# A change to a kernel

A Trainium2 kernel in raw Bass. Each change is traced through the code before it is run; then its result is given, and at the end why.

## The inputs

The reference program's inputs, by name, type and shape:

~~~text
x: float32 [16, 112, 512]
ctx_2048: float32 [16, 375, 512]
L0_attn_gamma: float32 [512]
L0_attn_beta: float32 [512]
L0_attn_W1: float32 [128, 512]
L0_attn_b1: float32 [128]
L0_attn_W2: float32 [64, 128]
L0_attn_b2: float32 [64]
L0_attn_W3: float32 [1, 64]
L0_attn_b3: float32 [1]
L0_attn_Wqkv: float32 [192, 512]
L0_attn_bqkv: float32 [192]
L0_attn_Wout: float32 [512, 64]
L0_attn_bout: float32 [512]
L0_xattn_Wq: float32 [512, 512]
L0_xattn_bq: float32 [512]
L0_xattn_Wkv: float32 [512, 1024]
L0_xattn_bkv: float32 [1024]
L0_xattn_Wp: float32 [512, 512]
L0_xattn_bp: float32 [512]
L0_ffn_w1: float32 [1408, 512]
L0_ffn_w2: float32 [1408, 512]
L0_ffn_w3: float32 [512, 1408]
~~~

## The kernel

This version passes the check below. Parts that the changes do not touch are left out, as marked.

~~~python
from contextlib import ExitStack
import numpy as np
import concourse.bass as bass
from concourse import mybir
ALU = mybir.AluOpType
ACT = mybir.ActivationFunctionType
F32 = mybir.dt.float32
BF16 = mybir.dt.bfloat16
FP16 = mybir.dt.float16
U16 = mybir.dt.uint16
X = mybir.AxisListType.X
ds = bass.ds
B, S, D = 16, 112, 512
ROWS = B * S
P = 128
RT = ROWS // P
DC = D // P
F1, F2 = 128, 64
SH, SD = 32, 2
SK = SH * SD
TOP = max(1, int(S * 0.1))
GI = 8
NG = S // GI
# ... lines 24 to 26 left out
KEYS = B * CTX
H, HD = 16, 32
KT = 125
NKT = KEYS // KT
NEXP = 3
MAGIC = 1.5 * 2.0 ** 23
FFN = 1408
MC = FFN // P
class Chain:
    def __init__(self, eng, sem, base=0):
        self.eng, self.sem, self.base, self.n = eng, sem, base, 0
    def link(self, ins, carrier=None):
        self.n += 1
        ins.then_inc(self.sem, 1)
        self.eng.wait_ge(self.sem, self.base + self.n)
        if carrier is not None:
            self.eng.memset(carrier, 0.0)
def rstd_newton(dve, chain, rstd, var, tmp):
    chain.link(dve.tensor_tensor(tmp, var, rstd, ALU.mult))
# ... lines 46 to 56 stand in the diff
        def pb(name, shape, dt=F32):
            return ctx.enter_context(nc.psum_tensor("p1_" + name, shape, dt))
        def sem(name):
            return ctx.enter_context(nc.semaphore("p1_" + name))
        xa = sb("xa", [S, B * D])
        w1 = sb("w1", [P, DC, F1])
        wqkv = sb("wqkv", [P, DC, 3 * SK])
        gamma, beta = sb("gamma", [P, DC]), sb("beta", [P, DC])
# ... lines 65 to 75 stand in the diff
        stats = sb("stats", [S, B * 6])
        mv = sb("mv", [S, B, 2])
        var, mean, rstd, tmp = (sb(n, [S, B]) for n in ("var", "mean", "rstd", "tmp"))
# ... lines 79 to 82 left out
        qkv = sb("qkv", [S, 2, 3 * SK])
# ... lines 84 to 91 stand in the diff
        wait_col = sb("wait_col", [S, 1])
        rest, rest2 = sb("rest", [S, S]), sb("rest2", [S, S])
        mask = sb("mask", [S, S], BF16)
# ... lines 95 to 100 left out
        ao = sb("ao", [S, P])
# ... lines 102 to 108 stand in the diff
        s_in = sem("s_in")
        s_w3z, s_w3g, s_aoz, s_stat, s_sqrt = sem("s_w3z"), sem("s_w3g"), sem("s_aoz"), sem("s_stat"), sem("s_sqrt")
        s_pc, s_prep, s_start = sem("s_pc"), sem("s_prep"), sem("s_start")
        s_xn, s_xT, s_xnT, s_hq, s_hb, s_hn, s_kvp = (sem(n) for n in ("s_xn", "s_xT", "s_xnT", "s_hq", "s_hb", "s_hn", "s_kvp"))
        s_pairv, s_paira, s_mm1, s_u, s_mm2 = (sem(n) for n in ("s_pairv", "s_paira", "s_mm1", "s_u", "s_mm2"))
# ... lines 114 to 121 stand in the diff
            (wqkv[:], a["WqkvT"].rearrange("(c p) f -> p c f", p=P)),
            (gamma[:], a["gamma"]),
            (beta[:], a["beta"]),
            (b1[:], a["b1"].rearrange("(p a) -> p a", a=1)),
# ... lines 126 to 134 stand in the diff
        def schedule(eng_steps, pair_step, last=None):
            for g in range(NG):
                pair_step(g)
                for at, step in eng_steps:
                    if at == g:
# ... lines 140 to 145 stand in the diff
                for half in range(2):
# ... lines 147 to 151 left out
        def _(sp):
            for out, src in loads:
                sp.dma_start(out, src).then_inc(s_in, 16)
            sp.wait_ge(s_w3z, 2)
# ... lines 156 to 166 stand in the diff
            dve.memset(w3g[:], 0.0).then_inc(s_w3z, 1)
            dve.sem_inc(s_mask, 1)
            dve.memset(ao[:], 0.0).then_inc(s_aoz, 1)
# ... lines 170 to 177 stand in the diff
            dve.wait_ge(s_stat, B)
            for b in range(B):
                dve.bn_aggr(mv[:, b, :], stats[:, 6 * b:6 * b + 6]).then_inc(s_stat, 1)
            dve.wait_ge(s_stat, 2 * B)
# ... lines 182 to 191 left out
            def project(b, par):
# ... lines 193 to 198 left out
                c.link(dve.tensor_tensor(kvr[:, 0, :], kv, kvp[:, par, 0, :], ALU.subtract))
                c.link(dve.tensor_copy(kvp[:, par, 1, :], kvr[:, 0, :]))
# ... lines 201 to 207 stand in the diff
                c.link(dve.max(best[:, 8:16], rest[:]))
                c.link(dve.memset(best[:, TOP:16], FLOOR), wait_col[:])
                c.link(dve.match_replace(rest2[:], best[:, 8:16], rest[:], FLOOR))
                dve.tensor_scalar(mask[:], rest2[:], FLOOR, None, ALU.is_equal).then_inc(s_mask, 1)
# ... lines 212 to 241 left out
            def run(b, par, post, prep):
# ... lines 243 to 253 left out
                else:
                    def pairs(g):
                        if g == 0:
                            dve.wait_ge(s_hn, b + 1)
# ... lines 258 to 264 stand in the diff
                    schedule(steps, pairs)
# ... lines 266 to 277 left out
        def _(act):
# ... lines 279 to 299 left out
            def run(b, par, post, prep):
# ... lines 301 to 305 left out
                if isinstance(b, int) and b == B:
                    for _, step in steps:
                        step()
                    return
# ... lines 310 to 316 stand in the diff
                def relus(g):
                    if g == 0:
                        act.wait_ge(s_hn, b + 1)
                        act.wait_ge(s_hb, b + 1)
                        for ahead in range(AHEAD):
                            pairs(ahead)
# ... lines 323 to 331 stand in the diff
            act.wait_ge(s_in, LOADED)
# ... lines 333 to 336 left out
        def _(pe):
# ... lines 338 to 346 left out
            def hqkv(b):
# ... lines 348 to 352 left out
                for c in range(DC):
                    ins = pe.matmul(ps_hq[0:S, 256:256 + 3 * SK], xnT[:, c, :], wqkv[:, c, :],
# ... lines 355 to 369 stand in the diff
            def gather(par, lo, signal):
# ... lines 371 to 386 left out
            def run(b, par, post, prep):
# ... lines 388 to 398 left out
                def layer2(g):
                    pe.wait_ge(s_pairv, NG * b + g + 1)
                    pe.wait_ge(s_paira, NG * b + g + 1)
                    if g >= 2 or not isinstance(b, int) or b > 0:
                        pe.wait_ge(s_u, NG * b + g - 1)
                    half = GI // 2 * S
                    for side in range(2):
# ... lines 406 to 417 stand in the diff
def layer_norm_rows(dve, c, y, stats, mv, mean, rstd, var, tmp, s_var, s_sqrt, sqrts):
# ... lines 419 to 422 left out
    dve.tensor_scalar(var[:], mv[:, :, 1], EPS, None, ALU.add).then_inc(s_var, 1)
    dve.wait_ge(s_var, sqrts)
# ... lines 425 to 431 stand in the diff
        def pb(name, shape, dt=F32):
# ... lines 433 to 442 stand in the diff
        qf, qn = sb("qf", [P, H, HD]), sb("qn", [P, H, HD])
        qi = sb("qi", [P, 2, D], BF16)
        am, rq = sb("am", [P, H]), sb("rq", [P, H])
# ... lines 446 to 467 stand in the diff
            sp.dma_start(qT_dram.rearrange("(c p) n -> p c n", p=P), qT[:]).then_inc(s["st"], 16)
# ... lines 469 to 475 stand in the diff
                    .then_inc(s["o"], 1)
            def queries(t):
                pe.wait_ge(s["tT"], t + 1)
# ... lines 479 to 501 left out
        def _(act):
            act.wait_ge(s["var"], 1)
            act.activation(tmp[:], var[:], ACT.Sqrt).then_inc(s["sqrt"], 1)
            for t in range(RT + 2):
# ... lines 506 to 509 left out
                if t >= 2:
                    u = t - 2
                    act.wait_ge(s["i"], u + 1)
                    act.activation(qT[:, :, u * P:(u + 1) * P], ps_i[:, u % 2, 0:D].rearrange("p (c n) -> p c n", c=DC),
                                   ACT.Copy).then_inc(s["qT"], 1)
# ... lines 515 to 521 stand in the diff
                dve.tensor_tensor(y[:, t, :], y[:, t, :], bout[:], ALU.add).then_inc(s["y"], 1)
# ... lines 523 to 529 left out
            for t in range(RT):
# ... lines 531 to 537 left out
                c.link(dve.tensor_scalar(rq[:], rq[:], SCALE, None, ALU.mult))
                c.link(dve.tensor_tensor(qn[:], qf[:], rq[:].unsqueeze(2).broadcast_to([P, H, HD]), ALU.mult))
# ... lines 540 to 546 stand in the diff
        def pb(name, shape, dt=F32):
            return ctx.enter_context(nc.psum_tensor("p3_" + name, shape, dt))
        def sem(name):
# ... lines 550 to 558 stand in the diff
        kd = sb("kd", [KT, R, D])
        kd2 = sb("kd2", [KT, 2, D])
        kd3 = sb("kd3", [KT, 2, D])
        part = sb("part", [KT, R, 3, D], BF16)
        kTs = sb("kTs", [P, 2, DC * 3, CH], BF16)
        vf = sb("vf", [KT, R, D])
# ... lines 565 to 580 stand in the diff
        LAG = 3
        def steps(eng, step):
# ... lines 583 to 593 left out
        def has(j, lag):
            return not (isinstance(j, int) and (j < lag or j - lag >= NKT))
# ... lines 596 to 603 stand in the diff
            def store_v(ch, half):
                for sub in range(2):
                    sp.wait_ge(s["vf"], 2 * ch + sub + 1)
# ... lines 607 to 634 left out
        def _(pool):
            def step(j, r):
                if has(j, 0):
                    pool.wait_ge(s["h"], j + 1)
                    later(pool, s["m"], j - 1)
                    later(pool, s["r3"], j - 1)
                    pool.tensor_tensor(kd2[:, r % 2, :], kd[:, r, :], part[:, r, 0, :], ALU.subtract)\
                        .then_inc(s["r2"], 1)
                if has(j, 1):
                    pool.wait_ge(s["m"], j)
                    pool.wait_ge(s["r2"], j)
                    later(pool, s["l"], j - 2)
                    pool.tensor_tensor(kd3[:, (r - 1) % 2, :], kd2[:, (r - 1) % 2, :], part[:, (r - 1) % R, 1, :],
                                       ALU.subtract).then_inc(s["r3"], 1)
            steps(pool, step)
            pool.wait_ge(s["vmax"], NKT)
# ... lines 651 to 657 stand in the diff
                    pe.wait_ge(s_ctx[half], 16 * (j // R + 1) if isinstance(j, int) else 16 * (quotient[0] + 1))
                    for w, (ps, done, used) in enumerate(((ps_k, s["k"], s["kf"]), (ps_v, s["v"], s["vf"]))):
                        later(pe, used, j - 1)
                        for c in range(DC):
                            ins = pe.matmul(ps[:, r % 2, :], ctxT[:, half, c, sub * KT:(sub + 1) * KT],
                                            wkv[:, c, w * D:(w + 1) * D], start=(c == 0), stop=(c == DC - 1))
                        ins.then_inc(done, 1)
                if has(j, LAG):
                    o = (r - LAG) % R
                    pe.wait_ge(s["l"], j - LAG + 1)
                    later(pe, s["ev"], j - LAG)
                    for c in range(DC):
                        for n in range(3):
                            ins = pe.transpose(ps_T[:, (c * 3 + n) // 8, (c * 3 + n) % 8, 0:KT],
                                               part[:, o, n, c * P:(c + 1) * P], identb[0:KT, 0:KT])
                    ins.then_inc(s["T"], 1)
# ... lines 674 to 683 left out
        def _(act):
            def step(j, r):
                if has(j, 0):
                    act.wait_ge(s["kd"], j + 1)
                    later(act, s["T"], j - R + 1)
                    act.activation(part[:, r, 0, :], kd[:, r, :], ACT.Copy).then_inc(s["h"], 1)
                if has(j, 1):
                    act.wait_ge(s["r2"], j)
                    act.activation(part[:, (r - 1) % R, 1, :], kd2[:, (r - 1) % 2, :], ACT.Copy).then_inc(s["m"], 1)
                if has(j, 2):
                    act.wait_ge(s["r3"], j - 1)
                    act.activation(part[:, (r - 2) % R, 2, :], kd3[:, (r - 2) % 2, :], ACT.Copy).then_inc(s["l"], 1)
                if has(j, LAG):
                    o = (r - LAG) % R
                    act.wait_ge(s["T"], j - LAG + 1)
                    if not (isinstance(j, int) and j - LAG < R):
                        if isinstance(j, int):
                            act.wait_ge(s_kst[o // 2], 16 * DC * ((j - LAG) // R))
                        else:
                            act.wait_ge(s_kst[o // 2], 16 * DC * (quotient[0] if r >= LAG else quotient[0] - 1))
                    for b, n in ((0, 8), (1, 4)):
                        ins = act.activation(kTs[:, o // 2, b * 8:b * 8 + n, (o % 2) * KT:(o % 2 + 1) * KT],
                                             ps_T[:, b, 0:n, 0:KT], ACT.Copy)
                    ins.then_inc(s["ev"], 1)
# ... lines 708 to 716 left out
            for j in range(NKT, NKT + LAG):
                step(j, j % R)
# ... lines 719 to 725 stand in the diff
                c = Chain(dve, s["chain"], LINKS * j)
                dve.wait_ge(s["k"], j + 1)
                dve.tensor_tensor(kf[:].rearrange("p h d -> p (h d)"), ps_k[:, r % 2, :], bk[:], ALU.add)\
                   .then_inc(s["kf"], 1)
# ... lines 730 to 732 left out
                dve.tensor_tensor(vf[:, r, :], ps_v[:, r % 2, :], bv[:], ALU.add).then_inc(s["vf"], 1)
# ... lines 734 to 741 left out
                dve.tensor_tensor(vmax[0:KT, :], vmax[0:KT, :], vf[:, r, :], ALU.max).then_inc(s["vmax"], 1)
# ... lines 743 to 753 left out
            c = Chain(dve, s["chain2"])
# ... lines 755 to 761 stand in the diff
        def pb(name, shape, dt=F32):
            return ctx.enter_context(nc.psum_tensor("p4_" + name, shape, dt))
        def sem(name):
            return ctx.enter_context(nc.semaphore("p4_" + name))
        SG = 6
        GW = KEYS // SG
        MW = GW // 2
        NB = 6
        TB = NKT // NB
# ... lines 771 to 775 left out
        vf, vn = sb("vf", [KT, NKT * HD]), sb("vn", [KT, NKT * HD])
        nsq = sb("nsq", [P, H * RT])
# ... lines 778 to 780 left out
        top = sb("top", [P, 2, SG])
        mx, bias = sb("mx", [P, 2]), sb("bias", [P, 2])
# ... lines 783 to 800 stand in the diff
                for part in range(3):
                    sp.dma_start(kT[part * HD:(part + 1) * HD, hp, :], kT_dram[part, ds(h * HD, HD), :])\
                      .then_inc(s_kq[hp], 16)
# ... lines 804 to 806 left out
                sp.sem_inc(s["free"], 1)
                sp.dma_start(vf[:].rearrange("p (j d) -> p j d", d=HD), vd[:, :, ds(h * HD, HD)]).then_inc(s["vf"], 16)
# ... lines 809 to 814 stand in the diff
        def is_first(n):
            return isinstance(n, int) and n == 0
        def heads(eng, first, step, finish):
            first()
# ... lines 819 to 827 stand in the diff
            with eng.Fori(0, H // 2 - 1) as k:
# ... lines 829 to 834 left out
        def _(pool):
# ... lines 836 to 844 left out
                pool.sem_inc(s["round"], 1)
                pool.tensor_scalar(vh[:, hp, :], vn[:], MAGIC, MAGIC, ALU.add, ALU.subtract).then_inc(s["vr"], 1)
            values(0, 0)
            values(1, 1)
            with pool.Fori(1, H // 2) as k:
                for hp in range(2):
                    values(2 * k + hp, hp)
# ... lines 852 to 858 stand in the diff
                later(pe, s["copy"], SG * n + g - 1)
# ... lines 860 to 863 left out
            def turn(n, i, t, hp, k):
# ... lines 865 to 877 left out
            def step(n, t, par, hp, k, last=False):
                if isinstance(t, int) and t == RT - 1:
                    nxt = (0, 1 - hp, k + hp)
                else:
                    nxt = (t + 1, hp, k)
                before = (t - 1, hp, k) if not (isinstance(t, int) and t == 0) else (RT - 1, 1 - hp, k + hp - 1)
                for g in range(SG):
                    if g == SG - 1 and isinstance(t, int) and t == 0:
                        pe.wait_ge(s["vr"], 2 * k + hp + 1)
                        later(pe, s["norm"], 2 * k + hp)
                    if not last:
                        products(n + 1, g, *nxt)
                    for lag, work in ((ATTEND, attend), (TURN, turn)):
                        if g >= lag:
                            work(n, g - lag, t, hp, k)
                        elif not is_first(n):
                            work(n - 1, g - lag + NB, *before)
# ... lines 895 to 905 left out
        def _(act):
            act.preload_act_table(ACT.Exp)
            act.wait_ge(s["nsq"], 1)
            def evac(n, i):
                act.wait_ge(s["T"], NB * n + i + 1)
                act.wait_ge(s["pv"], NB * n + i + 1)
                act.activation(et[:, i, :], ps_t[:, i % 2, :].bitcast(U16), ACT.Copy).then_inc(s["eva"], 1)
            def step(n, t, par, hp, k, last=False):
# ... lines 914 to 921 stand in the diff
                    if part == NEXP - 1:
                        evac(n, 1)
                    elif not is_first(n):
                        evac(n - 1, 2 * part + 3)
# ... lines 926 to 930 left out
        def _(dve):
            dve.tensor_scalar(nsq[:], sq[:].rearrange("p h t -> p (h t)"), -1.0, None, ALU.mult).then_inc(s["nsq"], 1)
# ... lines 933 to 942 left out
                dve.tensor_reduce(mx[:, par:par + 1], top[:, par, :], X, ALU.max).then_inc(s["top"], 1)
# ... lines 944 to 949 left out
                dve.tensor_copy(et[:, i, :], ps_t[:, i % 2, :].bitcast(U16)).then_inc(s["evd"], 1)
# ... lines 951 to 960 left out
            def step(n, t, par, hp, k, last=False):
                for g in range(SG):
                    if g >= COPY and (g - COPY) % 2 == 0:
                        evac(n, g - COPY)
                    if g < COPY and (g - COPY) % 2 == 0 and not is_first(n):
                        evac(n - 1, g - COPY + NB)
                    if not last:
                        copies(n + 1, g, 1 - par)
                if not last:
                    biases(n + 1, 1 - par)
                if isinstance(t, int) and t == 0 and not is_first(n):
                    normalise(2 * k + hp - 1, 1 - hp)
# ... lines 973 to 979 left out
                normalise(H - 1, 1)
# ... lines 981 to 987 stand in the diff
        def pb(name, shape, dt=F32):
# ... lines 989 to 1015 stand in the diff
            for i in range(3):
                pool.wait_ge(s["mass"], i + 1)
                pool.partition_all_reduce(total[:, i:i + 1], mass[:, i:i + 1], P, bass.bass_isa.ReduceOp.add)\
# ... lines 1019 to 1025 stand in the diff
                    for c in range(DC):
                        ins = pe.transpose(ps_t[:, t % 2, c, :], xo[:, t, c * P:(c + 1) * P], ident[:])
# ... lines 1028 to 1036 left out
            for t in range(RT):
# ... lines 1038 to 1042 left out
                ins.then_inc(s["xt"], 1)
# ... lines 1044 to 1050 stand in the diff
            act.wait_ge(s["var"], 1)
            act.activation(tmp[:], var[:], ACT.Sqrt).then_inc(s["sqrt"], 1)
            for t in range(RT + 1):
# ... lines 1054 to 1056 left out
                if t >= 1:
                    u = t - 1
                    act.wait_ge(s["xr"], u + 1)
                    act.activation(xl[:, :, u * P:(u + 1) * P], rest[:, u % 2, :, :], ACT.Copy, scale=1.0 / LOW)\
                       .then_inc(s["xl"], 1)
# ... lines 1062 to 1087 stand in the diff
                dve.wait_ge(s["y"], t + 1)
# ... lines 1089 to 1094 left out
            for t in range(RT):
                dve.wait_ge(s["xh"], t + 1)
# ... lines 1097 to 1103 stand in the diff
    with ExitStack() as ctx:
        def sb(name, shape, dt=F32):
            return ctx.enter_context(nc.sbuf_tensor("p6_" + name, shape, dt))
        def pb(name, shape, dt=F32):
            return ctx.enter_context(nc.psum_tensor("p6_" + name, shape, dt))
# ... lines 1109 to 1115 stand in the diff
        s = {n: sem("s_" + n) for n in "u sig hid hh rest hl o y var sqrt n out chain".split()}
# ... lines 1117 to 1236 left out
def decoder(nc, a, out):
    x1_dram = nc.dram_tensor("x1_rows", (ROWS, D), F32, kind="Internal").ap()
    qT_dram = nc.dram_tensor("q_ints_T", (D, ROWS), BF16, kind="Internal").ap()
    kT_dram = nc.dram_tensor("k_parts_T", (3, D, KEYS), BF16, kind="Internal").ap()
    v_dram = nc.dram_tensor("v_rows", (KEYS, D), F32, kind="Internal").ap()
    with ExitStack() as ctx:
# ... lines 1243 to 1259 stand in the diff
    import concourse.bacc as _bacc
# ... lines 1261 to 1265 left out
    at = _np.arange(S)
# ... lines 1267 to 1287 left out
~~~

## The check

Each version is built for the chip and then run in the instruction-level simulator with its race detector on. The run must end, and the outputs must be finite and agree with the reference within bounds. A version can fail by a data race, a semaphore race, a deadlock, NaN or inf, wrong values, a read of memory that it has not written, or a refusal by the build. The simulator fills memory that was never written with NaN and refuses most reads of bytes that still belong to an earlier tile. The race detector takes semaphore waits and drains, with what follows from them, as order. Queue order serves between TensorE's matmuls and transposes, except in the row-tile case below; on another engine it does not order a compute instruction's write after an earlier compute instruction's read, whatever the distance. It also counts as data races, when nothing orders them, two engines on one PSUM bank and 32-partition quadrant, reads included; two matmuls from different row tiles of one tiling mode into one bank and quadrant; and two Pool instructions in which different Q7 cores both read or both write the same 16 partitions, the cores being counted from each operand's start partition. A wait on an engine's compute instruction covers its earlier compute instructions. Most reads of SBUF or PSUM bytes last written under another tensor's name are refused, padding included.

## Change 1, to the kernel above

~~~diff
--- before.py
+++ after.py
@@ -46,11 +46,12 @@
     chain.link(dve.tensor_tensor(tmp, tmp, rstd, ALU.mult))
     chain.link(dve.tensor_scalar(tmp, tmp, -0.5, 1.5, ALU.mult, ALU.add))
     chain.link(dve.tensor_tensor(rstd, rstd, tmp, ALU.mult))
-def sparse_attention(nc, a, aoT):
+def sparse_attention(nc, a, aoT, ident, identb, ahead):
     POSTL = 18
     PREPL = 5
     RING = NG // 2
-    SIDES = 2 * NG
+    QUAD = 32
+    HALF = S // 2
     with ExitStack() as ctx:
         def sb(name, shape, dt=F32):
             return ctx.enter_context(nc.sbuf_tensor("p1_" + name, shape, dt))
@@ -65,11 +66,9 @@
         b1, b2 = sb("b1", [P, 1]), sb("b2", [P, 1])
         w2 = sb("w2", [F1, F2])
         w3 = sb("w3", [P, 2])
-        w3g = sb("w3g", [P, NG * (SIDES + 2)])
-        b3 = sb("b3", [SIDES, 1])
+        w3g = sb("w3g", [P, RING * (QUAD + 2)])
+        b3 = sb("b3", [2 * QUAD, 1])
         bqkv = sb("bqkv", [S, 3 * SK])
-        ident = sb("ident", [P, P])
-        identb = sb("identb", [S, S], BF16)
         tri = sb("tri", [S, S], BF16)
         offdiag = sb("offdiag", [S, S])
         rank = sb("rank", [S, TOP, S], BF16)
@@ -84,8 +83,8 @@
         kvp = sb("kvp", [S, 2, 3, 2 * SK], BF16)
         kvr = sb("kvr", [S, 2, 2 * SK])
         pair = sb("pair", [F1, RING, GI * S])
-        u = sb("u", [P, 2, GI // 2 * S])
-        sims = sb("sims", [SIDES, GI // 2 * S])
+        u = sb("u", [P, RING, GI // 2 * S])
+        sims = sb("sims", [2 * QUAD, GI // 2 * S])
         simr = sb("simr", [S, S])
         sim = sb("sim", [S, S])
         best = sb("best", [S, 16])
@@ -102,7 +101,7 @@
         ps_xT = pb("ps_xT", [P, DC, P])
         ps_hq = pb("ps_hq", [P, 512])
         ps_u = pb("ps_u", [P, 2, 512])
-        ps_sim = pb("ps_sim", [SIDES, 512])
+        ps_sim = pb("ps_sim", [2 * QUAD, 512])
         ps_one = pb("ps_one", [P, 512])
         ps_g = pb("ps_g", [S, 2, 512])
         NH1 = 512 // SK
@@ -114,8 +113,8 @@
         s_sims, s_sim, s_mask, s_mT, s_mTs, s_cum, s_oh = (sem(n) for n in ("s_sims", "s_sim", "s_mask", "s_mT", "s_mTs", "s_cum", "s_oh"))
         s_gk, s_sc, s_ex, s_gv, s_ao, s_aoT, s_aoTs = (sem(n) for n in ("s_gk", "s_sc", "s_ex", "s_gv", "s_ao", "s_aoT", "s_aoTs"))
         AHEAD = 2
-        V, T, A = (3, 5, 7, 10, 11, 0, 13), (3, 5, 7, 9, 11, 0, 3), (9, 12, 2, 4)
-        DV = 7
+        V, T, A = (4, 6, 8, 11, 13, 0, 13), (3, 5, 6, 9, 13, 0, 2), (9, 13, 1, 5)
+        DV = 5
         loads = [
             (xa[:].rearrange("s (b d) -> s b d", b=B), a["x"].rearrange("b s d -> s b d")),
             (w1[:], a["W1T"].rearrange("(c p) f -> p c f", p=P)),
@@ -126,9 +125,9 @@
             (b2[0:F2], a["b2"].rearrange("(p a) -> p a", a=1)),
             (b2[F2:P], a["b2"].rearrange("(p a) -> p a", a=1)),
             (w2[:], a["W2T"]),
-            (b3[:], a["b3"].rearrange("(p a) -> p a", a=1).broadcast_to([SIDES, 1])),
+            (b3[:], a["b3"].rearrange("(p a) -> p a", a=1).broadcast_to([2 * QUAD, 1])),
             (bqkv[:], a["bqkv"].rearrange("(p a) -> p a", p=1).broadcast_to([S, 3 * SK])),
-            (ident[:], a["ident"]), (identb[:], a["identb"][0:S, 0:S]), (tri[:], a["tri"]),
+            (ident[:], a["ident"]), (identb[:], a["identb"]), (tri[:], a["tri"]),
             (offdiag[:], a["offdiag"]), (rank[:], a["rank"]),
         ]
         LOADED = 16 * len(loads) + 32
@@ -140,6 +139,8 @@
                         step()
             if last:
                 last()
+        def row(g, r):
+            return HALF * (g % 2) + GI * (g // 2) + r
         def batches(eng, run):
             run(0, 0, post=False, prep=True)
             with eng.Fori(0, (B - 2) // 2) as k:
@@ -156,11 +157,15 @@
             w3col = a["W3"].rearrange("a f -> f a")
             sp.dma_start(w3[0:F2, 0:1], w3col).then_inc(s_in, 16)
             sp.dma_start(w3[F2:P, 1:2], w3col).then_inc(s_in, 16)
+            for inputs in ahead:
+                fetch(sp, inputs)
             with sp.Fori(0, B) as b:
                 sp.wait_ge(s_sims, b + 1)
                 sp.wait_ge(s_mask, b + 1)
-                sp.dma_start(simr[:], sims[:].rearrange("m (r j) -> m r j", j=S)).then_inc(s_sim, 16)
-            sp.wait_ge(s_sim, 16 * B)
+                for odd in range(2):
+                    sp.dma_start(simr[odd * HALF:(odd + 1) * HALF, :],
+                                 sims[odd * QUAD:odd * QUAD + NG, :].rearrange("m (r j) -> m r j", j=S)).then_inc(s_sim, 16)
+            sp.wait_ge(s_sim, 32 * B)
         @block.vector
         def _(dve):
             dve.memset(w3[:], 0.0).then_inc(s_w3z, 1)
@@ -170,8 +175,8 @@
             dve.wait_ge(s_in, LOADED)
             dve.wait_ge(s_aoz, 1)
             dve.wait_ge(s_w3z, 2)
-            dve.tensor_copy(w3g[:].rearrange("p (g c) -> p g c", g=NG)[:, :, 0:2],
-                            w3[:].unsqueeze(1).broadcast_to([P, NG, 2])).then_inc(s_w3g, 1)
+            dve.tensor_copy(w3g[:].rearrange("p (m c) -> p m c", m=RING)[:, :, 0:2],
+                            w3[:].unsqueeze(1).broadcast_to([P, RING, 2])).then_inc(s_w3g, 1)
             start = Chain(dve, s_start)
             with dve.Fori(0, B) as b:
                 dve.bn_stats(stats[:, ds(b * 6, 6)], xa[:, ds(b * D, D)]).then_inc(s_stat, 1)
@@ -201,7 +206,7 @@
                 c.link(dve.tensor_tensor(kvr[:, 1, :], kvr[:, 0, :], kvp[:, par, 1, :], ALU.subtract))
                 dve.tensor_copy(kvp[:, par, 2, :], kvr[:, 1, :]).then_inc(s_kvp, 1)
             def topk(b, c):
-                dve.wait_ge(s_sim, 16 * (b + 1))
+                dve.wait_ge(s_sim, 32 * (b + 1))
                 c.link(dve.tensor_tensor(sim[:], simr[:], offdiag[:], ALU.mult), wait_col[:])
                 c.link(dve.max(best[:, 0:8], sim[:]), wait_col[:])
                 c.link(dve.match_replace(rest[:], best[:, 0:8], sim[:], FLOOR), wait_col[:])
@@ -258,7 +263,7 @@
                             dve.wait_ge(s_hb, b + 1)
                         later(dve, s_mm1, NG * b + g - RING + 1)
                         for r in range(DV):
-                            i = GI * g + r
+                            i = row(g, r)
                             ins = dve.tensor_scalar(pair[:, g % RING, r * S:(r + 1) * S], hn[:, par, :],
                                                     hb[:, par, i:i + 1], 0.0, ALU.add, ALU.max)
                         ins.then_inc(s_pairv, 1)
@@ -310,7 +315,7 @@
                 def pairs(g):
                     later(act, s_mm1, NG * b + g - RING + 1)
                     for r in range(DV, GI):
-                        i = GI * g + r
+                        i = row(g, r)
                         ins = act.activation(pair[:, g % RING, r * S:(r + 1) * S], hn[:, par, :], ACT.Relu,
                                              bias=hb[:, par, i:i + 1])
                     ins.then_inc(s_paira, 1)
@@ -323,9 +328,8 @@
                     if g + AHEAD < NG:
                         pairs(g + AHEAD)
                     act.wait_ge(s_mm1, NG * b + g + 1)
-                    if g >= 2 or not isinstance(b, int) or b > 0:
-                        act.wait_ge(s_mm2, NG * b + g - 1)
-                    act.activation(u[:, g % 2, :], ps_u[:, g % 2, 0:GI // 2 * S], ACT.Relu,
+                    later(act, s_mm2, NG * b + g - RING + 1)
+                    act.activation(u[:, g % RING, :], ps_u[:, g % 2, 0:GI // 2 * S], ACT.Relu,
                                    bias=b2[:, 0:1]).then_inc(s_u, 1)
                 schedule(steps, relus)
             act.sem_inc(s_aoTs, 1)
@@ -355,15 +359,17 @@
                                     start=(c == 0), stop=(c == DC - 1))
                 ins.then_inc(s_hq, 1)
             def layer3(b, g):
-                pe.wait_ge(s_u, NG * b + g + 1)
+                if g % 2 == 0:
+                    pe.wait_ge(s_u, NG * b + g + 2)
                 if g == 0 and (not isinstance(b, int) or b > 0):
                     pe.wait_ge(s_sims, b)
-                pe.matmul(ps_sim[:, 0:GI // 2 * S], w3g[:, g * SIDES:(g + 1) * SIDES], u[:, g % 2, :],
-                          start=(g == 0), stop=(g == NG - 1)).then_inc(s_mm2, 1)
+                at = g % 2 * QUAD
+                pe.matmul(ps_sim[at:at + QUAD, 0:GI // 2 * S], w3g[:, g // 2 * QUAD:(g // 2 + 1) * QUAD],
+                          u[:, g % RING, :], start=(g < 2), stop=(g >= NG - 2)).then_inc(s_mm2, 1)
             def mask_back(b):
                 pe.wait_ge(s_mask, b + 2)
                 pe.wait_ge(s_aoTs, b + 1)
-                pe.transpose(ps_one[:].bitcast(BF16)[0:S, 0:S], mask[:], identb[:]).then_inc(s_mT, 1)
+                pe.transpose(ps_one[:].bitcast(BF16)[0:S, 0:S], mask[:], identb[0:S, 0:S]).then_inc(s_mT, 1)
             def count(b):
                 pe.wait_ge(s_mTs, b + 1)
                 pe.matmul(ps_one[0:S, 0:S], tri[:], maskT[:], start=True, stop=True).then_inc(s_cum, 1)
@@ -406,12 +412,20 @@
                         ins = pe.matmul(ps_u[side * F2:(side + 1) * F2, g % 2, 0:half], w2[:],
                                         pair[:, g % RING, side * half:(side + 1) * half], start=True, stop=True)
                     ins.then_inc(s_mm1, 1)
-                    if g >= 1:
-                        layer3(b, g - 1)
-                schedule(steps, layer2, last=lambda: layer3(b, NG - 1))
+                    if g >= 2 and g % 2 == 0:
+                        layer3_pair(g - 2)
+                def layer3_pair(g):
+                    layer3(b, g)
+                    layer3(b, g + 1)
+                schedule(steps, layer2, last=lambda: layer3_pair(NG - 2))
             transpose_x(0)
             hqkv(0)
             batches(pe, run)
+def fetch(sp, inputs):
+    for out, src in inputs[1]:
+        sp.dma_start(out, src).then_inc(inputs[2], 16)
+def row_of(vector, rows):
+    return vector.rearrange("(o n) -> o n", o=1).broadcast_to([rows, vector.shape[0]])
 def later(eng, sem, value):
     if not isinstance(value, int) or value > 0:
         eng.wait_ge(sem, value)
@@ -425,7 +439,15 @@
     dve.wait_ge(s_sqrt, sqrts)
     c.link(dve.reciprocal(rstd[:], tmp[:]))
     rstd_newton(dve, c, rstd[:], var[:], tmp[:])
-def project_queries(nc, a, aoT, sq, x1_dram, qT_dram):
+def query_inputs(nc, ctx, a):
+    y, wout, wq, bout, bq = (ctx.enter_context(nc.sbuf_tensor("p2_" + n, shape, F32)) for n, shape in (
+        ("y", [P, RT, D]), ("wout", [SK, D]), ("wq", [P, DC, D]), ("bout", [P, D]), ("bq", [P, D])))
+    return (y, wout, wq, bout, bq), [
+        (y[:], a["x"].rearrange("b s d -> (b s) d").rearrange("(t p) d -> p t d", p=P)),
+        (wout[:], a["WoutT"]), (wq[:], a["Wq"].rearrange("(c p) n -> p c n", p=P)),
+        (bout[:], row_of(a["bout"], P)), (bq[:], row_of(a["bq"], P)),
+    ], ctx.enter_context(nc.semaphore("p2_s_in"))
+def project_queries(nc, a, inputs, aoT, sq, ident, identb, x1_dram, qT_dram):
     with ExitStack() as ctx:
         def sb(name, shape, dt=F32):
             return ctx.enter_context(nc.sbuf_tensor("p2_" + name, shape, dt))
@@ -433,10 +455,7 @@
             return ctx.enter_context(nc.psum_tensor("p2_" + name, shape, dt))
         def sem(name):
             return ctx.enter_context(nc.semaphore("p2_" + name))
-        y = sb("y", [P, RT, D])
-        wout, wq = sb("wout", [SK, D]), sb("wq", [P, DC, D])
-        bout, bq = sb("bout", [P, D]), sb("bq", [P, D])
-        ident, identb = sb("ident", [P, P]), sb("identb", [P, P], BF16)
+        (y, wout, wq, bout, bq), loads, s_in = inputs
         stats, mv = sb("stats", [P, RT, 6]), sb("mv", [P, RT, 2])
         mean, rstd, var, tmp = (sb(n, [P, RT]) for n in ("mean", "rstd", "var", "tmp"))
         yT = sb("yT", [P, 2, DC, P])
@@ -446,22 +465,13 @@
         qT = sb("qT", [P, DC, ROWS], BF16)
         ps_o, ps_t, ps_q = pb("ps_o", [P, 2, D]), pb("ps_t", [P, 2, DC, P]), pb("ps_q", [P, 2, D])
         ps_i = pb("ps_i", [P, 2, 2 * D], BF16)
-        names = "in o y var sqrt x1 c t tT q qi i qT st"
+        names = "o y var sqrt x1 c t tT q qi i qT st"
         s = {n: sem("s_" + n) for n in names.split()}
-        loads = [
-            (y[:], a["x"].rearrange("b s d -> (b s) d").rearrange("(t p) d -> p t d", p=P)),
-            (wout[:], a["WoutT"]), (wq[:], a["Wq"].rearrange("(c p) n -> p c n", p=P)),
-            (bout[:], a["bout"].rearrange("(o n) -> o n", o=1).broadcast_to([P, D])),
-            (bq[:], a["bq"].rearrange("(o n) -> o n", o=1).broadcast_to([P, D])),
-            (ident[:], a["ident"]), (identb[:], a["identb"]),
-        ]
         LOADED = 16 * len(loads)
         SCALE = float(1.0 / np.sqrt(HD))
         block = ctx.enter_context(nc.Block())
         @block.sync
         def _(sp):
-            for out, src in loads:
-                sp.dma_start(out, src).then_inc(s["in"], 16)
             sp.wait_ge(s["x1"], RT)
             sp.dma_start(x1_dram.rearrange("(t p) d -> p t d", p=P), y[:]).then_inc(s["st"], 16)
             sp.wait_ge(s["qT"], RT)
@@ -469,7 +479,7 @@
             sp.wait_ge(s["st"], 32)
         @block.tensor
         def _(pe):
-            pe.wait_ge(s["in"], LOADED)
+            pe.wait_ge(s_in, LOADED)
             for t in range(RT):
                 later(pe, s["y"], t - 1)
                 pe.matmul(ps_o[:, t % 2, :], aoT[:, t * P:(t + 1) * P], wout[:], start=True, stop=True)\
@@ -515,7 +525,7 @@
         @block.vector
         def _(dve):
             c = Chain(dve, sem("s_chain"))
-            dve.wait_ge(s["in"], LOADED)
+            dve.wait_ge(s_in, LOADED)
             for t in range(RT):
                 dve.wait_ge(s["o"], t + 1)
                 c.link(dve.scalar_tensor_tensor(y[:, t, :], y[:, t, :], 2.0, ps_o[:, t % 2, :], ALU.mult, ALU.add))
@@ -540,7 +550,14 @@
                 later(dve, s["i"], t - 1)
                 dve.tensor_scalar(qi[:, t % 2, :], qn[:].rearrange("p h d -> p (h d)"), MAGIC, MAGIC,
                                   ALU.add, ALU.subtract).then_inc(s["qi"], 1)
-def project_keys(nc, a, svr, rv, kT_dram, v_dram):
+def key_inputs(nc, ctx, a):
+    wkv, bk, bv = (ctx.enter_context(nc.sbuf_tensor("p3_" + n, shape, F32)) for n, shape in (
+        ("wkv", [P, DC, 2 * D]), ("bk", [KT, D]), ("bv", [KT, D])))
+    return (wkv, bk, bv), [
+        (wkv[:], a["Wkv"].rearrange("(c p) n -> p c n", p=P)),
+        (bk[:], row_of(a["bkv"][0:D], KT)), (bv[:], row_of(a["bkv"][D:2 * D], KT)),
+    ], ctx.enter_context(nc.semaphore("p3_s_in"))
+def project_keys(nc, a, inputs, svr, rv, identb, kT_dram, v_dram):
     with ExitStack() as ctx:
         def sb(name, shape, dt=F32):
             return ctx.enter_context(nc.sbuf_tensor("p3_" + name, shape, dt))
@@ -550,9 +567,7 @@
             return ctx.enter_context(nc.semaphore("p3_" + name))
         R = 4
         CH = 2 * KT
-        wkv = sb("wkv", [P, DC, 2 * D])
-        bk, bv = sb("bk", [KT, D]), sb("bv", [KT, D])
-        identb = sb("identb", [P, P], BF16)
+        (wkv, bk, bv), loads, s_in = inputs
         ctxT = sb("ctxT", [P, 2, DC, CH])
         kf, kn = sb("kf", [KT, H, HD]), sb("kn", [KT, H, HD])
         am, sk, rk = sb("am", [KT, H]), sb("sk", [KT, H]), sb("rk", [KT, H])
@@ -565,16 +580,10 @@
         vmax, vall = sb("vmax", [P, D]), sb("vall", [P, D])
         ps_k, ps_v = pb("ps_k", [KT, 2, D]), pb("ps_v", [KT, 2, D])
         ps_T = pb("ps_T", [P, 2, 16, P], BF16)
-        s = {n: sem("s_" + n) for n in ("in ctx k v kf vf kd h m l r2 r3 T ev kst chain vmax vmz vr chain2").split()}
+        s = {n: sem("s_" + n) for n in ("ctx k v kf vf kd h m l r2 r3 T ev kst chain vmax vmz vr chain2").split()}
         s_ctx = [s["ctx"], sem("s_ctx1")]
         s_kst = [s["kst"], sem("s_kst1")]
         s_vst = [sem(f"s_vst_{i}") for i in range(R)]
-        loads = [
-            (wkv[:], a["Wkv"].rearrange("(c p) n -> p c n", p=P)),
-            (bk[:], a["bkv"][0:D].rearrange("(o n) -> o n", o=1).broadcast_to([KT, D])),
-            (bv[:], a["bkv"][D:2 * D].rearrange("(o n) -> o n", o=1).broadcast_to([KT, D])),
-            (identb[:], a["identb"]),
-        ]
         LOADED = 16 * len(loads)
         NCH = NKT // 2
         ctxT_d = a["ctxT"].rearrange("(c p) n -> p c n", p=P)
@@ -596,8 +605,6 @@
         block = ctx.enter_context(nc.Block())
         @block.sync
         def _(sp):
-            for out, src in loads:
-                sp.dma_start(out, src).then_inc(s["in"], 16)
             def load(ch, half):
                 later(sp, s["v"], 2 * (ch - 1))
                 sp.dma_start(ctxT[:, half, :, :], ctxT_d[:, :, ds(ch * CH, CH)]).then_inc(s_ctx[half], 16)
@@ -651,7 +658,7 @@
             pool.partition_all_reduce(vall[:], vmax[:], P, bass.bass_isa.ReduceOp.max).then_inc(s["vr"], 1)
         @block.tensor
         def _(pe):
-            pe.wait_ge(s["in"], LOADED)
+            pe.wait_ge(s_in, LOADED)
             def step(j, r):
                 if has(j, 0):
                     half, sub = r // 2, r % 2
@@ -719,7 +726,7 @@
         @block.vector
         def _(dve):
             dve.memset(vmax[:], 0.0).then_inc(s["vmz"], 1)
-            dve.wait_ge(s["in"], LOADED)
+            dve.wait_ge(s_in, LOADED)
             dve.wait_ge(s["vmz"], 1)
             LINKS = 6
             def tile(j, r):
@@ -755,7 +762,7 @@
             dve.wait_ge(s["vr"], 1)
             c.link(dve.tensor_scalar(svr[:], vall[:], 1.0 / 127.0, 1e-8, ALU.mult, ALU.max))
             c.link(dve.reciprocal(rv[:], svr[:]))
-def cross_attention(nc, a, sq, svr, rv, xo, qT_dram, kT_dram, v_dram):
+def cross_attention(nc, sq, svr, rv, xo, identb, ahead, qT_dram, kT_dram, v_dram):
     with ExitStack() as ctx:
         def sb(name, shape, dt=F32):
             return ctx.enter_context(nc.sbuf_tensor("p4_" + name, shape, dt))
@@ -783,18 +790,17 @@
         sums = sb("sums", [P, 2, RT * NEXP])
         den, rden = sb("den", [P, RT]), sb("rden", [P, RT])
         on = sb("on", [P, RT, HD])
-        identb = sb("identb", [P, P], BF16)
         ps_s = pb("ps_s", [P, 2, 2, 512])
         ps_t = pb("ps_t", [KT, 2, TB * P], BF16)
         ps_o = pb("ps_o", [P, 2, 512])
-        s = {n: sem("s_" + n) for n in "id turn nsq qk copy top bias exp T evd eva pv chain norm vf vn vr free round".split()}
+        s = {n: sem("s_" + n) for n in "nsq qk copy top bias exp T evd eva pv chain norm vf vn vr free round".split()}
         s_kq = [sem("s_kq0"), sem("s_kq1")]
         ND = 6
+        FEW = 4
         TURN, COPY, ATTEND = 3, 4, 6
         block = ctx.enter_context(nc.Block())
         @block.sync
         def _(sp):
-            sp.dma_start(identb[:], a["identb"]).then_inc(s["id"], 16)
             def load(h, hp):
                 if not isinstance(h, int) or h >= 2:
                     sp.wait_ge(s["qk"], SG * RT * (h - 1))
@@ -809,6 +815,7 @@
             vd = v_dram.rearrange("(j p) d -> p j d", p=KT)
             load(0, 0)
             load(1, 1)
+            fetch(sp, ahead)
             with sp.Fori(1, H // 2) as k:
                 for hp in range(2):
                     load(2 * k + hp, hp)
@@ -819,9 +826,9 @@
             step(0, 0, 0, 0, 0)
             def head(k, hp, last):
                 base = RT * (2 * k + hp)
-                with eng.Fori(0, (RT - 2) // 2) as m:
-                    for half in range(2):
-                        step(base + 2 * m + 1 + half, 2 * m + 1 + half, 1 - half, hp, k)
+                with eng.Fori(0, (RT - 2) // FEW) as m:
+                    for i in range(FEW):
+                        step(base + FEW * m + 1 + i, FEW * m + 1 + i, (1 + i) % 2, hp, k)
                 step(base + RT - 1, RT - 1, 1, hp, k, last=last)
                 if not last:
                     step(base + RT, 0, 0, 1 - hp, k + hp)
@@ -852,7 +859,6 @@
         @block.tensor
         def _(pe):
             pe.sem_inc(s["pv"], NB)
-            pe.wait_ge(s["id"], 16)
             def products(n, g, t, hp, k):
                 if g == 0 and isinstance(t, int) and t == 0:
                     pe.wait_ge(s_kq[hp], 16 * ND * (k + 1))
@@ -914,8 +920,7 @@
                 for part in range(NEXP):
                     if part == 0:
                         act.wait_ge(s["bias"], n + 1)
-                    later(act, s["T"], NB * (n - 1) + (part + 1) * NB // NEXP)
-                    act.sem_inc(s["turn"], 1)
+                        act.sem_inc(s["free"], 1)
                     act.activation(e[:, part * EP:(part + 1) * EP], sc[:, par, part * EP:(part + 1) * EP], ACT.Exp,
                                    bias=bias[:, par:par + 1], scale=sq[:].rearrange("p h t -> p (h t)")[:, ds(n, 1)],
                                    accum_out=sums[:, hp, ds(t * NEXP + part, 1)]).then_inc(s["exp"], 1)
@@ -981,7 +986,16 @@
             dve.memset(den[:], 1.0).then_inc(s["norm"], 1)
             heads(dve, first, step, finish)
 LOW = 2.0 ** -12
-def output_projection(nc, a, xo, y, t1, t2, t3, xh, xl, x1_dram):
+def weight_sources(a):
+    return [a[n].rearrange("(c p) n -> p c n", p=P) for n in ("w1T", "w2T", "w3T")]
+def projection_inputs(nc, ctx, a):
+    wp, bp, raw = (ctx.enter_context(nc.sbuf_tensor("p5_" + n, shape, F32)) for n, shape in (
+        ("wp", [P, DC, D]), ("bp", [P, D]), ("raw", [P, DC * FFN])))
+    return (wp, bp, raw), [
+        (wp[:], a["Wp"].rearrange("(c p) n -> p c n", p=P)), (bp[:], row_of(a["bp"], P)),
+        (raw[:].rearrange("p (c n) -> p c n", c=DC), weight_sources(a)[0]),
+    ], ctx.enter_context(nc.semaphore("p5_s_in"))
+def output_projection(nc, a, inputs, ident, xo, y, t1, t2, t3, xh, xl, x1_dram):
     with ExitStack() as ctx:
         def sb(name, shape, dt=F32):
             return ctx.enter_context(nc.sbuf_tensor("p5_" + name, shape, dt))
@@ -989,27 +1003,22 @@
             return ctx.enter_context(nc.psum_tensor("p5_" + name, shape, dt))
         def sem(name):
             return ctx.enter_context(nc.semaphore("p5_" + name))
-        wp, bp = sb("wp", [P, DC, D]), sb("bp", [P, D])
-        ident = sb("ident", [P, P])
-        raw = sb("raw", [P, DC * FFN])
+        (wp, bp, raw), loads, s_in = inputs
         mass, total, thr = sb("mass", [P, 3]), sb("total", [P, 3]), sb("thr", [P, 2, 3])
         stats, mv = sb("stats", [P, RT, 6]), sb("mv", [P, RT, 2])
         mean, rstd, var, tmp = (sb(n, [P, RT]) for n in ("mean", "rstd", "var", "tmp"))
         yT = sb("yT", [P, 2, DC, P])
         rest = sb("rest", [P, 2, DC, P])
         ps_t, ps_o = pb("ps_t", [P, 2, DC, P]), pb("ps_o", [P, 2, D])
-        s = {n: sem("s_" + n) for n in "in raw x t tT o y var sqrt n xt xh xr xl mass total tern chain".split()}
-        WD = [a["w1T"].rearrange("(c p) n -> p c n", p=P), a["w2T"].rearrange("(c p) n -> p c n", p=P),
-              a["w3T"].rearrange("(c p) n -> p c n", p=P)]
+        s = {n: sem("s_" + n) for n in "raw x t tT o y var sqrt n xt xh xr xl mass total tern low chain".split()}
         block = ctx.enter_context(nc.Block())
         @block.sync
         def _(sp):
-            sp.dma_start(wp[:], a["Wp"].rearrange("(c p) n -> p c n", p=P)).then_inc(s["in"], 16)
-            sp.dma_start(bp[:], a["bp"].rearrange("(o n) -> o n", o=1).broadcast_to([P, D])).then_inc(s["in"], 16)
-            sp.dma_start(ident[:], a["ident"]).then_inc(s["in"], 16)
             sp.dma_start(y[:], x1_dram.rearrange("(t p) d -> p t d", p=P)).then_inc(s["x"], 16)
-            for i, w in enumerate(WD):
-                later(sp, s["tern"], i)
+            for i in (1, 2):
+                w = weight_sources(a)[i]
+                sp.wait_ge(s["mass"], i)
+                sp.wait_ge(s["tern"], i)
                 sp.dma_start(raw[:].rearrange("p (c n) -> p c n", c=w.shape[1]), w).then_inc(s["raw"], 16)
         @block.gpsimd
         def _(pool):
@@ -1019,7 +1028,7 @@
                     .then_inc(s["total"], 1)
         @block.tensor
         def _(pe):
-            pe.wait_ge(s["in"], 48)
+            pe.wait_ge(s_in, 16 * len(loads))
             for t in range(RT + 1):
                 if t < RT:
                     later(pe, s["tT"], t - 1)
@@ -1044,7 +1053,22 @@
         @block.scalar
         def _(act):
             act.preload_act_table(ACT.Sqrt)
+            def weigh(i):
+                if i == 0:
+                    act.wait_ge(s_in, 16 * len(loads))
+                else:
+                    act.wait_ge(s["raw"], 16 * i)
+                act.activation((t1, t2, t3)[i][:, 0, :], raw[:], ACT.Abs, accum_out=mass[:, i:i + 1]).then_inc(s["mass"], 1)
+            def low(i):
+                act.wait_ge(s["tern"], i + 1)
+                t = (t1, t2, t3)[i]
+                act.activation(t[:, 1, :], t[:, 0, :], ACT.Copy, scale=LOW).then_inc(s["low"], 1)
+            weigh(0)
             for t in range(RT):
+                if t in (4, 7):
+                    weigh(t // 3)
+                if t in (5, 8, 12):
+                    low(t // 4 - 1)
                 act.wait_ge(s["t"], t + 1)
                 later(act, s["o"], t - 1)
                 act.activation(yT[:, t % 2, :, :], ps_t[:, t % 2, :, :], ACT.Copy).then_inc(s["tT"], 1)
@@ -1062,26 +1086,19 @@
         @block.vector
         def _(dve):
             c = Chain(dve, s["chain"])
-            def weigh(i):
-                dve.wait_ge(s["raw"], 16 * (i + 1))
-                dve.tensor_reduce(mass[:, i:i + 1], raw[:], X, ALU.add, apply_absolute_value=True)\
-                   .then_inc(s["mass"], 1)
             def ternary(i):
                 dve.wait_ge(s["total"], i + 1)
                 c.link(dve.tensor_scalar(thr[:, 0, i:i + 1], total[:, i:i + 1], 0.5 / (D * FFN), 0.5e-8, ALU.mult, ALU.add))
                 c.link(dve.tensor_scalar(thr[:, 1, i:i + 1], thr[:, 0, i:i + 1], -1.0, None, ALU.mult))
                 hi, lo = (t1, t2, t3)[i][:, 0, :], (t1, t2, t3)[i][:, 1, :]
                 c.link(dve.tensor_scalar(lo, raw[:], thr[:, 1, i:i + 1], None, ALU.is_lt))
-                c.link(dve.scalar_tensor_tensor(hi, raw[:], thr[:, 0, i:i + 1], lo, ALU.is_gt, ALU.subtract))
-                dve.tensor_scalar(lo, hi, LOW, None, ALU.mult).then_inc(s["tern"], 1)
-            weigh(0)
-            dve.wait_ge(s["in"], 48)
+                dve.scalar_tensor_tensor(hi, raw[:], thr[:, 0, i:i + 1], lo, ALU.is_gt, ALU.subtract)\
+                   .then_inc(s["tern"], 1)
+            dve.wait_ge(s_in, 16 * len(loads))
             dve.wait_ge(s["x"], 16)
             for t in range(RT):
-                if t in (3, 7, 11):
+                if t in (2, 5, 9):
                     ternary(t // 4)
-                if t in (5, 9):
-                    weigh(t // 4)
                 dve.wait_ge(s["o"], t + 1)
                 c.link(dve.tensor_tensor(y[:, t, :], y[:, t, :], ps_o[:, t % 2, :], ALU.add))
                 dve.tensor_tensor(y[:, t, :], y[:, t, :], bp[:], ALU.add).then_inc(s["y"], 1)
@@ -1097,7 +1114,7 @@
                 later(dve, s["xl"], t - 1)
                 dve.tensor_tensor(rest[:, t % 2, :, :], ps_t[:, t % 2, :, :], xh[:, :, t * P:(t + 1) * P], ALU.subtract)\
                    .then_inc(s["xr"], 1)
-def feed_forward(nc, y, t1, t2, t3, xh, xl, out):
+def feed_forward(nc, room, y, t1, t2, t3, xh, xl, out):
     CT = 2
     CR = CT * P
     NC = RT // CT
@@ -1109,7 +1126,8 @@
         def sem(name):
             return ctx.enter_context(nc.semaphore("p6_" + name))
         sig, hid, rest = sb("sig", [P, 2, CR]), sb("hid", [P, 2, CR]), sb("rest", [P, 2, CR])
-        hh, hl = sb("hh", [P, 2, MC, CR], FP16), sb("hl", [P, 2, MC, CR], FP16)
+        parts = room[:].bitcast(FP16).rearrange("p (part h m r) -> p part h m r", part=2, h=2, m=MC)
+        hh, hl = parts[:, 0], parts[:, 1]
         stats, mv = sb("stats", [P, RT * 6]), sb("mv", [P, RT, 2])
         mean, rstd, var, tmp = (sb(n, [P, RT]) for n in ("mean", "rstd", "var", "tmp"))
         ps_1, ps_2, ps_o = pb("ps_1", [P, 2, 512]), pb("ps_2", [P, 2, 512]), pb("ps_o", [P, 2, D])
@@ -1243,17 +1261,23 @@
         def sb(name, shape, dt=F32):
             return ctx.enter_context(nc.sbuf_tensor(name, shape, dt))
         sq, svr, rv = sb("q_scales", [P, H, RT]), sb("v_scales", [P, D]), sb("v_scale_inverses", [P, D])
-        with nc.sbuf_tensor("aoT", [SK, ROWS], F32) as aoT:
-            sparse_attention(nc, a, aoT)
-            project_queries(nc, a, aoT, sq, x1_dram, qT_dram)
-        project_keys(nc, a, svr, rv, kT_dram, v_dram)
+        ident, identb = sb("ident", [P, P]), sb("identb", [P, P], BF16)
+        with ExitStack() as for_keys:
+            of_keys = key_inputs(nc, for_keys, a)
+            with ExitStack() as for_queries:
+                of_queries = query_inputs(nc, for_queries, a)
+                aoT = for_queries.enter_context(nc.sbuf_tensor("aoT", [SK, ROWS], F32))
+                sparse_attention(nc, a, aoT, ident, identb, (of_queries, of_keys))
+                project_queries(nc, a, of_queries, aoT, sq, ident, identb, x1_dram, qT_dram)
+            project_keys(nc, a, of_keys, svr, rv, identb, kT_dram, v_dram)
         xo = sb("xo", [P, RT, D])
-        cross_attention(nc, a, sq, svr, rv, xo, qT_dram, kT_dram, v_dram)
+        of_projection = projection_inputs(nc, ctx, a)
+        cross_attention(nc, sq, svr, rv, xo, identb, of_projection, qT_dram, kT_dram, v_dram)
         y = sb("y", [P, RT, D])
         t1, t2, t3 = (sb(n, [P, 2, DC * FFN], BF16) for n in ("t1", "t2", "t3"))
         xh, xl = sb("xh", [P, DC, ROWS], FP16), sb("xl", [P, DC, ROWS], FP16)
-        output_projection(nc, a, xo, y, t1, t2, t3, xh, xl, x1_dram)
-        feed_forward(nc, y, t1, t2, t3, xh, xl, out)
+        output_projection(nc, a, of_projection, ident, xo, y, t1, t2, t3, xh, xl, x1_dram)
+        feed_forward(nc, of_projection[0][2], y, t1, t2, t3, xh, xl, out)
 def kernel(**inputs):
     import numpy as _np
     import ml_dtypes as _ml
~~~

### Trace

1. Hunks in order.
- Phase 1 constants: `SIDES` goes, `QUAD = 32` and `HALF = 56` come. `w3g`, `b3`, `sims` and `ps_sim` change shape and `u` grows to RING slots. `ident` and `identb` become parameters.
- The step places `V, T, A` and `DV` change, and `row(g, r)` reorders the rows.
- SP fetches later inputs and splits the `simr` DMA in two. `s_sim` counts 32 per batch.
- ACT's `u` ring waits on `s_mm2`. `layer3` is issued in pairs into two quadrants.
- Phases 2, 3 and 5 take inputs allocated earlier, each group with its own `s_in`.
- Phase 4: `identb` is shared, there are `FEW = 4` steps per trip, the ACT wait on `s["T"]` is removed, and `sem_inc` moves to `free`.
- Phase 5: the absolute sums and the LOW copies move to ACT, with new places.
- Phase 6: `hh` and `hl` become views of `raw`.

2. Weights of `layer3`. RT = 14, NG = 14, RING = 7. `w3g` has 7*34 = 238 columns, with w3 at 34m and 34m+1. Slice m starts at 32m, so w3 sits at 2m and 2m+1. For m = 0 that is 0,1; for m = 3 it is 6,7; for m = 6 it is 12,13, and the slice ends at 224. The neighbouring blocks sit at 2m-34 and 2m+34, both outside 0..31. Rows 0..13 of each quadrant therefore hold the results.

3. Does the row order return correctly? DMA `odd` reads partitions 32*odd..+13, 4 rows each, into 56*odd..+55. Row = 56*odd + 4*(2*(g//2)+side) + r. `row(g, 4*side+r)` is 56*(g%2)+8*(g//2)+4*side+r, which is equal. For g = 13, r = 7 it is 56+48+7 = 111. Each side counts 56*112 elements, and dim 0 carries the partitions on both sides.

4. Two accumulation groups share the `ps_sim` bank. `start=(g < 2)` opens g = 0 on partitions 0..31 and g = 1 on 32..63. The Trainium skill's PSUM page says `first_mm` clears the bits of the bank only on the quadrants written, and that groups in different quadrants are independent. Both matmuls have K = 128, so there are no differing row tiles. The wait on `s_sims` at g = 0 also precedes g = 1.

5. Ring of `u`. ACT writes slot g%7 after `s_mm2` >= 14b+g-6, meaning layer 3 of g-7 is done. g = 7 waits for 1, and g = 13 waits for 7. PE issues pair g-2 at even g after `s_u` >= 14b+g. At g = 8 the pair (6,7) needs u[7], which needs mm2 >= 1, met by the pair issued at g = 2. The last pair waits for 14b+14, and u[13] needs 14b+7, already issued. `ps_u` reuse still waits on `s_u`. The odd g reads under its even partner's +2 wait. No cycle.

6. Can `s_sim` be met early? At batch b the wait is 32(b+1), every DMA so far. The next DMAs wait for `s_mask` b+2; with the initial increment that means mask b is done, hence after the top-k wait. So the value is exact. The writer of `sims` is left out; its guard against the outgoing DMAs cannot be read.

7. New places `V, T, A`. The step lists are left out. With the pair ring, DVE at g needs mm1 >= 14b+g-6. A PE blocked after layer2(3) permits DVE to reach 4, blocked at 6 permits 8, and blocked at 9 permits 11 and 13. ACT at 13 needs mm1 14, which PE issues before its step at 13. ACT at 1 needs 2, met before PE's step at 2. The printed relations show no cycle.

8. Early inputs: who writes them before the first read? `fetch` writes p2 and p3 buffers under their own names, in allocations that enclose phase 1. Phase 2 PE and DVE wait `s_in` for 80, phase 3 PE and DVE for 48. Both are full counts, so no partial meeting. `ident` and `identb` arrive in phase 1's `loads`; the transpose of `mask` now slices `identb[0:S, 0:S]`. Stack exits are last-in first-out.

9. Space. Persistent: 896+2048+2048+512+256 = 5760. Late phases: xo 28672, wp 8192, bp 2048, raw 22528, y 28672, t1..t3 67584, xh and xl 28672, together 192128 with the persistent part. Phase 5 adds yT 4096, rest 4096 and under 1 KiB, about 201100 of about 212,800. Phase 6 adds 6144 plus small tiles. Phase 1 adds 70656 of inputs and aoT to xa 32768, pair 25088, u 12544 and smaller tiles; it cannot be totalled, and the printed part is well below the limit.

10. Phase 4, removed ACT wait: is `e` overwritten while PE still transposes it? Part p of step n needed T >= 6(n-1)+2(p+1). Before part 0, step n-1 ended with `evac(n, 1)`, which waited for 6(n-1)+2. After part 0, `evac(n-1, 3)` waits for 6(n-1)+4, part 1's value. After part 1, `evac(n-1, 5)` waits for 6(n-1)+6, part 2's value. Every removed wait is repeated by an earlier one on the same engine.

11. `s["free"]` is now raised by SP and ACT. No printed line waits on it, and SP's use has the same shape as the old `turn`. The loop: (14-2)//4 = 3 trips cover t = 1..12 with parity 1,0,1,0, then t = 13 with parity 1. That matches the old sequence.

12. Phase 5 hazards. ACT `weigh(0)` writes t1[:,0] and mass. Pool waits for mass, DVE for total, and only then overwrites `hi`; that is ordered. `low(0)` waits for tern 1 before writing `lo`, after the DVE read of it. SP reloads `raw` after mass i and tern i, covering both readers. DVE's later read of `raw` follows raw -> ACT -> mass -> total. The ScalarE tables page says the accumulator adds the fp32 results, so bf16 output does not spoil the sum; `mass` is F32.

13. Phase 5 deadlock? ACT at t=4 needs raw 16, hence tern 1, from DVE at t=2, which needs o up to 2: issued. ACT at 7 needs tern 2 from DVE at 5, needing o 5 and mass 2: available after ACT t=4. ACT at 12 needs tern 3 from DVE at 9, needing o 9 and mass 3: available. Closed.

14. `room` as FP16 has 11264 elements; 2*2*11*256 = 11264. `hh` and `hl` are disjoint halves, written under the name of `raw` in a later block.

15. Forecast: the riskiest new access is the unguarded-looking Exp write of `e`, closed by the `evac` waits in step 10. What remains open is the left-out guard of `sims` and the hidden step lists. Nothing printed fails, so a pass is the likelier result.

Verdict before the run: it passes the check (chance of passing: 80 in 100).

### Result

The version passed the check.

## Why change 1 passed

A near version failed with a data race:

~~~text
RaceCondition: Single-core race (core 0)
WRITE(p5_raw) without proper synchronization with prior op READ(p5_raw) which is Activation instruction #2639, but this WRITE is only synchronized with Activation instructions through #2638. The current op is SDMA packets on HWDGE queue of SP (qSPDynamicHW) engines 0,1,2,3,4,5,6,7,8,9,10,11,12,13,14,15 (#344 on engine 0).
Prior Instruction I-10820 : ACT Activation wait:S[p5_s_in]>=48 out=[dt.bfloat16@t1_set:[[11264, 128], [1, 5632]], dt.float32@p5_mass_set:[[3, 128], [1, 1]]] in=[dt.float32@p5_raw_set:[[5632, 128], [1, 5632]], 0, 1, 0] func=ActivationFunctionType.Abs  update:S[p5_s_mass]++1
[cut]
~~~

From that version to this one:

~~~diff
--- before.py
+++ after.py
@@ -1018,5 +1018,6 @@
             for i in (1, 2):
                 w = weight_sources(a)[i]
-                later(sp, s["tern"], i - 1)
+                sp.wait_ge(s["mass"], i)
+                sp.wait_ge(s["tern"], i)
                 sp.dma_start(raw[:].rearrange("p (c n) -> p c n", c=w.shape[1]), w).then_inc(s["raw"], 16)
         @block.gpsimd
~~~

The weak place is the single buffer `raw` in the output projection. It is filled three times, and each filling has two kinds of reader: `weigh` on ACT and `ternary` on DVE. `projection_inputs` loads the first weight early, so the SP loop handles only i = 1 and 2, each overwriting weight i - 1.

In the near version the only guard was `later(sp, s["tern"], i - 1)`. At i = 1 the value is 0, and `later` then emits no wait. Nothing ordered the DMA into `p5_raw` after the first `weigh`. The message names this pair: an ACT Abs instruction waiting for `S[p5_s_in]>=48` and reading `p5_raw`, against a write on the SP queue. At i = 2 it would have waited only for tern 1, which leaves out the readers of weight 1 (not run as a separate case).

Here `sp.wait_ge(s["mass"], i)` orders the DMA after the i-th ACT read. `sp.wait_ge(s["tern"], i)` orders it after the last DVE read of that weight. By the code, tern i already follows total i and therefore mass i, so the second wait alone would carry both. The deciding rule comes from the check: a write must be ordered after another engine's earlier compute reads by semaphore waits and drains, with what follows from them.

On a chip. No chip run of this version is shown, and a pass in the simulator leaves that open.

The trace in hindsight. The forecast was right. Step 12 decided it: "SP reloads `raw` after mass i and tern i, covering both readers". That is the pair the near version's message names. Step 13 shows that the new waits close no cycle: tern 1, 2 and 3 come from DVE at t = 2, 5 and 9, before ACT depends on them.

The recounts agree, among them 238 columns of `w3g`, T values 6(n-1)+2, +4 and +6, and 11264 FP16 elements.

Step 15 ranked the Exp write of `e` as the riskiest access; the near run shows the reload of `raw` was at least as exposed. The pass settles, for the simulator, the doubts resting on left-out lines: the writer of `sims` in step 6, the step lists in step 7 and the phase 1 space total in step 9.

To carry over. When the first filling of a reused buffer moves out of its reload loop, recount each remaining reload's wait at its first trip. For a single buffer whose semaphore rises once per filling, it must equal the number of fillings already consumed, follow every reader on every engine, and not fall to 0 where the helper then emits no wait.
